# First-tile weight splitting reworked to handle two weight groups per pass, with its schedule, staging ring and semaphores

A Trainium2 kernel in raw Bass, reviewed for correctness before it was run.

## The reference

~~~python
import numpy as np
import jax
import jax.numpy as jnp
def _softmax(x, axis=-1):
    return jax.nn.softmax(x, axis=axis)
def _gelu(x):
    return jax.nn.gelu(x, approximate=True)
def _silu(x):
    return jax.nn.silu(x)
def _sigmoid(x):
    return jax.nn.sigmoid(x)
def _layernorm(x, axis=-1, eps=1e-05):
    m = jnp.mean(x, axis=axis, keepdims=True)
    v = jnp.var(x, axis=axis, keepdims=True)
    return (x - m) / jnp.sqrt(v + eps)
def _scatter_add(tgt, idx, src, axis=0):
    return tgt.at[idx].add(src)
def _segment_sum(src, seg, n):
    return jax.ops.segment_sum(src, seg, n)
kernel_name = 'mk_dlrm_tower_d1_rec_r8_fc21fe'
def setup_inputs(seed: int=0):
    np.random.seed(seed)
    _w = jnp.asarray
    def _rec_inputs():
        import jax
        import jax.numpy as jnp
        _tk = jax.random.key(seed)
        dense_ctx = jax.random.normal(jax.random.fold_in(_tk, 190), (2048, 16), jnp.float32)
        ids = jnp.stack([jax.random.randint(jax.random.fold_in(_tk, 200 + f), (2048,), 0, v, jnp.int32) for f, v in enumerate([1250, 1250, 1250, 1250, 125000, 125000, 125000, 1250, 1250, 1250, 12500, 1250, 12500, 1000, 1000, 1000, 12500, 1250, 1250, 1250, 12500, 12500, 1250, 1000, 1000, 1250, 1000, 1250, 12500, 1000, 1000, 1000])], axis=1)
        tbl_0 = 0.05 * jax.random.normal(jax.random.fold_in(_tk, 500 + 0), (1250, 64), jnp.float32)
        tbl_1 = 0.05 * jax.random.normal(jax.random.fold_in(_tk, 500 + 1), (1250, 64), jnp.float32)
        tbl_2 = 0.05 * jax.random.normal(jax.random.fold_in(_tk, 500 + 2), (1250, 64), jnp.float32)
        tbl_3 = 0.05 * jax.random.normal(jax.random.fold_in(_tk, 500 + 3), (1250, 64), jnp.float32)
        tbl_4 = 0.05 * jax.random.normal(jax.random.fold_in(_tk, 500 + 4), (125000, 64), jnp.float32)
        tbl_5 = 0.05 * jax.random.normal(jax.random.fold_in(_tk, 500 + 5), (125000, 64), jnp.float32)
        tbl_6 = 0.05 * jax.random.normal(jax.random.fold_in(_tk, 500 + 6), (125000, 64), jnp.float32)
        tbl_7 = 0.05 * jax.random.normal(jax.random.fold_in(_tk, 500 + 7), (1250, 64), jnp.float32)
        tbl_8 = 0.05 * jax.random.normal(jax.random.fold_in(_tk, 500 + 8), (1250, 64), jnp.float32)
        tbl_9 = 0.05 * jax.random.normal(jax.random.fold_in(_tk, 500 + 9), (1250, 64), jnp.float32)
        tbl_10 = 0.05 * jax.random.normal(jax.random.fold_in(_tk, 500 + 10), (12500, 64), jnp.float32)
        tbl_11 = 0.05 * jax.random.normal(jax.random.fold_in(_tk, 500 + 11), (1250, 64), jnp.float32)
        tbl_12 = 0.05 * jax.random.normal(jax.random.fold_in(_tk, 500 + 12), (12500, 64), jnp.float32)
        tbl_13 = 0.05 * jax.random.normal(jax.random.fold_in(_tk, 500 + 13), (1000, 64), jnp.float32)
        tbl_14 = 0.05 * jax.random.normal(jax.random.fold_in(_tk, 500 + 14), (1000, 64), jnp.float32)
        tbl_15 = 0.05 * jax.random.normal(jax.random.fold_in(_tk, 500 + 15), (1000, 64), jnp.float32)
        tbl_16 = 0.05 * jax.random.normal(jax.random.fold_in(_tk, 500 + 16), (12500, 64), jnp.float32)
        tbl_17 = 0.05 * jax.random.normal(jax.random.fold_in(_tk, 500 + 17), (1250, 64), jnp.float32)
        tbl_18 = 0.05 * jax.random.normal(jax.random.fold_in(_tk, 500 + 18), (1250, 64), jnp.float32)
        tbl_19 = 0.05 * jax.random.normal(jax.random.fold_in(_tk, 500 + 19), (1250, 64), jnp.float32)
        tbl_20 = 0.05 * jax.random.normal(jax.random.fold_in(_tk, 500 + 20), (12500, 64), jnp.float32)
        tbl_21 = 0.05 * jax.random.normal(jax.random.fold_in(_tk, 500 + 21), (12500, 64), jnp.float32)
        tbl_22 = 0.05 * jax.random.normal(jax.random.fold_in(_tk, 500 + 22), (1250, 64), jnp.float32)
        tbl_23 = 0.05 * jax.random.normal(jax.random.fold_in(_tk, 500 + 23), (1000, 64), jnp.float32)
        tbl_24 = 0.05 * jax.random.normal(jax.random.fold_in(_tk, 500 + 24), (1000, 64), jnp.float32)
        tbl_25 = 0.05 * jax.random.normal(jax.random.fold_in(_tk, 500 + 25), (1250, 64), jnp.float32)
        tbl_26 = 0.05 * jax.random.normal(jax.random.fold_in(_tk, 500 + 26), (1000, 64), jnp.float32)
        tbl_27 = 0.05 * jax.random.normal(jax.random.fold_in(_tk, 500 + 27), (1250, 64), jnp.float32)
        tbl_28 = 0.05 * jax.random.normal(jax.random.fold_in(_tk, 500 + 28), (12500, 64), jnp.float32)
        tbl_29 = 0.05 * jax.random.normal(jax.random.fold_in(_tk, 500 + 29), (1000, 64), jnp.float32)
        tbl_30 = 0.05 * jax.random.normal(jax.random.fold_in(_tk, 500 + 30), (1000, 64), jnp.float32)
        tbl_31 = 0.05 * jax.random.normal(jax.random.fold_in(_tk, 500 + 31), (1000, 64), jnp.float32)
        _rk = jax.random.fold_in(_tk, 7)
        W_top1 = 0.0441942 * jax.random.normal(jax.random.fold_in(_tk, 801), (512, 512), jnp.float32)
        W_top2 = 0.0441942 * jax.random.normal(jax.random.fold_in(_tk, 802), (512, 256), jnp.float32)
        W_top3 = 0.0625 * jax.random.normal(jax.random.fold_in(_tk, 803), (256, 1), jnp.float32)
        b_top1 = jnp.zeros((512,), jnp.float32)
        b_top2 = jnp.zeros((256,), jnp.float32)
        return (dense_ctx, ids, tbl_0, tbl_1, tbl_2, tbl_3, tbl_4, tbl_5, tbl_6, tbl_7, tbl_8, tbl_9, tbl_10, tbl_11, tbl_12, tbl_13, tbl_14, tbl_15, tbl_16, tbl_17, tbl_18, tbl_19, tbl_20, tbl_21, tbl_22, tbl_23, tbl_24, tbl_25, tbl_26, tbl_27, tbl_28, tbl_29, tbl_30, tbl_31, W_top1, b_top1, W_top2, b_top2, W_top3)
    dense_ctx, ids, tbl_0, tbl_1, tbl_2, tbl_3, tbl_4, tbl_5, tbl_6, tbl_7, tbl_8, tbl_9, tbl_10, tbl_11, tbl_12, tbl_13, tbl_14, tbl_15, tbl_16, tbl_17, tbl_18, tbl_19, tbl_20, tbl_21, tbl_22, tbl_23, tbl_24, tbl_25, tbl_26, tbl_27, tbl_28, tbl_29, tbl_30, tbl_31, W_top1, b_top1, W_top2, b_top2, W_top3 = _rec_inputs()
    def _L0_rec_setup():
        import jax, jax.numpy as jnp
        import numpy as np
        FIELDS = 32
        EMBED = 64
        BATCH = 1024
        PAIR = FIELDS * (FIELDS - 1) // 2
        def _pair_ids(fields):
            pairs = np.array([(i, j) for i in range(fields - 1) for j in range(i + 1, fields)], dtype=np.int32)
            return (jnp.asarray(pairs[:, 0]), jnp.asarray(pairs[:, 1]))
        key = jax.random.key(seed)
        k1, k2 = jax.random.split(key)
        inputs = jax.random.normal(k1, (BATCH, FIELDS, EMBED), dtype=jnp.float32)
        w = 0.05 * jax.random.normal(k2, (PAIR, EMBED, EMBED), dtype=jnp.float32)
        return {'inputs': inputs, 'w': w}
    _L0_rec_all = _L0_rec_setup()
    _L0_rec_in = {k: v for k, v in _L0_rec_all.items() if k in ('w',)}
    del _L0_rec_all
    return {'dense_ctx': dense_ctx, 'ids': ids, 'tbl_0': tbl_0, 'tbl_1': tbl_1, 'tbl_2': tbl_2, 'tbl_3': tbl_3, 'tbl_4': tbl_4, 'tbl_5': tbl_5, 'tbl_6': tbl_6, 'tbl_7': tbl_7, 'tbl_8': tbl_8, 'tbl_9': tbl_9, 'tbl_10': tbl_10, 'tbl_11': tbl_11, 'tbl_12': tbl_12, 'tbl_13': tbl_13, 'tbl_14': tbl_14, 'tbl_15': tbl_15, 'tbl_16': tbl_16, 'tbl_17': tbl_17, 'tbl_18': tbl_18, 'tbl_19': tbl_19, 'tbl_20': tbl_20, 'tbl_21': tbl_21, 'tbl_22': tbl_22, 'tbl_23': tbl_23, 'tbl_24': tbl_24, 'tbl_25': tbl_25, 'tbl_26': tbl_26, 'tbl_27': tbl_27, 'tbl_28': tbl_28, 'tbl_29': tbl_29, 'tbl_30': tbl_30, 'tbl_31': tbl_31, 'W_top1': W_top1, 'b_top1': b_top1, 'W_top2': W_top2, 'b_top2': b_top2, 'W_top3': W_top3, 'L0_rec_w': _L0_rec_in['w']}
def reference(dense_ctx, ids, tbl_0, tbl_1, tbl_2, tbl_3, tbl_4, tbl_5, tbl_6, tbl_7, tbl_8, tbl_9, tbl_10, tbl_11, tbl_12, tbl_13, tbl_14, tbl_15, tbl_16, tbl_17, tbl_18, tbl_19, tbl_20, tbl_21, tbl_22, tbl_23, tbl_24, tbl_25, tbl_26, tbl_27, tbl_28, tbl_29, tbl_30, tbl_31, W_top1, b_top1, W_top2, b_top2, W_top3, L0_rec_w):
    import jax
    import jax.numpy as jnp
    def _L0_rec_ref(inputs, w):
        import jax, jax.numpy as jnp
        import numpy as np
        FIELDS = 32
        EMBED = 64
        BATCH = 1024
        PAIR = FIELDS * (FIELDS - 1) // 2
        def _pair_ids(fields):
            pairs = np.array([(i, j) for i in range(fields - 1) for j in range(i + 1, fields)], dtype=np.int32)
            return (jnp.asarray(pairs[:, 0]), jnp.asarray(pairs[:, 1]))
        ids_x, ids_y = _pair_ids(FIELDS)
        p = inputs[:, ids_x, :]
        q = inputs[:, ids_y, :]
        pw = jnp.einsum('bpi,pij->bpj', p, w)
        out = jnp.einsum('bpj,bpj->bp', pw, q)
        return out
    e = jnp.stack([tbl_0[ids[:, 0]], tbl_1[ids[:, 1]], tbl_2[ids[:, 2]], tbl_3[ids[:, 3]], tbl_4[ids[:, 4]], tbl_5[ids[:, 5]], tbl_6[ids[:, 6]], tbl_7[ids[:, 7]], tbl_8[ids[:, 8]], tbl_9[ids[:, 9]], tbl_10[ids[:, 10]], tbl_11[ids[:, 11]], tbl_12[ids[:, 12]], tbl_13[ids[:, 13]], tbl_14[ids[:, 14]], tbl_15[ids[:, 15]], tbl_16[ids[:, 16]], tbl_17[ids[:, 17]], tbl_18[ids[:, 18]], tbl_19[ids[:, 19]], tbl_20[ids[:, 20]], tbl_21[ids[:, 21]], tbl_22[ids[:, 22]], tbl_23[ids[:, 23]], tbl_24[ids[:, 24]], tbl_25[ids[:, 25]], tbl_26[ids[:, 26]], tbl_27[ids[:, 27]], tbl_28[ids[:, 28]], tbl_29[ids[:, 29]], tbl_30[ids[:, 30]], tbl_31[ids[:, 31]]], axis=1)
    z = _L0_rec_ref(e, L0_rec_w)
    z = z.reshape(z.shape[0], -1)
    h = jnp.concatenate([z, dense_ctx], axis=1)
    h = jnp.maximum(h @ W_top1 + b_top1, 0.0)
    h = jnp.maximum(h @ W_top2 + b_top2, 0.0)
    y = h @ W_top3
    return y
_drawn_inputs = setup_inputs
def setup_inputs(seed=0):
    import zlib
    import numpy as np
    out = dict(_drawn_inputs(seed))
    spreads = {'b_top1': (0.0, 0.1), 'b_top2': (0.0, 0.1)}
    factors = {'tbl_0': 6.428,
     'tbl_1': 5.987,
     'tbl_2': 5.677,
     'tbl_3': 5.661,
     'tbl_4': 4.81,
     'tbl_5': 6.151,
     'tbl_6': 5.598,
     'tbl_7': 4.816,
     'tbl_8': 5.653,
     'tbl_9': 5.574,
     'tbl_10': 5.534,
     'tbl_11': 5.337,
     'tbl_12': 5.454,
     'tbl_13': 5.104,
     'tbl_14': 5.908,
     'tbl_15': 5.651,
     'tbl_16': 5.072,
     'tbl_17': 5.806,
     'tbl_18': 5.055,
     'tbl_19': 5.652,
     'tbl_20': 5.228,
     'tbl_21': 5.394,
     'tbl_22': 5.702,
     'tbl_23': 5.869,
     'tbl_24': 5.743,
     'tbl_25': 5.311,
     'tbl_26': 5.656,
     'tbl_27': 5.656,
     'tbl_28': 5.833,
     'tbl_29': 5.615,
     'tbl_30': 5.514,
     'tbl_31': 6.085}
    for name, (base, spread) in spreads.items():
        noise = np.random.default_rng([zlib.crc32(name.encode()), seed]).standard_normal(out[name].shape)
        drawn = base * np.exp(spread * noise) if base else spread * noise
        out[name] = jnp.asarray(drawn.astype(out[name].dtype))
    for name, factor in factors.items():
        out[name] = (out[name] * factor).astype(out[name].dtype)
    return out
~~~

## The kernel before

This version passed the check below.

~~~python
from contextlib import ExitStack
import concourse.bass as bass
import numpy as np
from concourse import mybir
FIELDS, EMBED, BATCH, DENSE = 32, 64, 2048, 16
H1, H2 = 512, 256
P = 128
TB = 512
TILES = BATCH // TB
BLOCKS = TB // P
TWINS = FIELDS // 2
def pair_row(i, j):
    return i * (2 * FIELDS - i - 1) // 2 + j - i - 1
def chunk_order():
    chunks = []
    for i in range(FIELDS - 2, -1, -1):
        chunks += [("twin", i, m) for m in range(i // 2 + 1, TWINS)]
        if i % 4 == 0:
            chunks.append(("odd", i, i // 4))
    return chunks
CHUNKS = chunk_order()
STEP = 4
STEPS = len(CHUNKS) // STEP
UNITS = len(CHUNKS) // 2
SLOTS = 32 // 2
ZBANKS = 4
TWIN_CHUNKS = [c for c in CHUNKS if c[0] == "twin"]
ODD = FIELDS // 4
LAG = 2
WG = 8
WGROUPS = len(TWIN_CHUNKS) // WG
WCOLS = WG * P
MLP = H1 // P + H2 // P + 1
def chunk_pairs(chunk):
    kind, i, m = chunk
    if kind == "twin":
        return [(i, 2 * m), (i, 2 * m + 1)]
    return [(4 * m, 4 * m + 1), (4 * m + 2, 4 * m + 3)]
def z_row(c, half):
    bank, step, group = c // (STEP * SLOTS), c % (STEP * SLOTS) // STEP, c % STEP
    return bank * P + 32 * group + 2 * step + half
def dense_row(d):
    return (ZBANKS - 1) * P + 32 * (d // 4) + 28 + d % 4
GATHER_RING, MOV_RING, W_RING, RAW_RING, PROD_RING = 8, 6, 8, 3, 6
W_AHEAD = 3
def tile_schedule(first):
    group_end = {}
    seen = 0
    for c, chunk in enumerate(CHUNKS):
        if chunk[0] == "twin":
            seen += 1
            if seen % WG == 0:
                group_end[seen // WG - 1] = c // STEP
    def arrives(k):
        return 2.9 * (k + 1) + 2.7
    if first:
        ev = [("W", 0), ("W", 1), ("T", 0), ("W", 2), ("W", 3), ("W", 4), ("T", 1), ("W", 5), ("W", 6), ("T", 2)]
    else:
        ev = [("W", 0), ("W", 1), ("W", 2), ("T", 0), ("R",), ("Z", ZBANKS - 1), ("T", 1), ("M", 0), ("T", 2),
              ("M", 1)]
    next_t, next_m, next_w, clock = 3, 2, 7 if first else W_AHEAD, arrives(2) + 1.5
    for t in range(STEPS):
        lowest = min(i for _, i, _ in CHUNKS[STEP * t:STEP * t + STEP])
        needed = (FIELDS - 1 - lowest) // 2
        while next_t < TWINS and (
                next_t <= needed or first and clock >= arrives(next_t) and next_t <= needed + 1
                or not first and lowest <= (35 if next_t <= 6 else 33) - 2 * next_t):
            if next_t == needed:
                clock = max(clock, arrives(next_t) + 2.2)
            ev.append(("T", next_t))
            next_t += 1
        ev.append(("S", t))
        clock += 1
        while next_w < WGROUPS and (next_w - W_AHEAD < 0 or group_end[next_w - W_AHEAD] <= t if not first else
                                    next_w < W_RING or group_end[next_w - W_RING] <= t - 1):
            ev.append(("W", next_w))
            next_w += 1
        if next_m < MLP:
            ev.append(("M", next_m))
            next_m += 1
        if t == MLP:
            ev.append(("D",))
        if t >= SLOTS and (t - LAG) % SLOTS == SLOTS - 1:
            ev.append(("Z", t // SLOTS - 1))
    return ev
CHUNK_OF_ODD = {m: c for c, (kind, _, m) in enumerate(CHUNKS) if kind == "odd"}
TWIN_INDEX = {c: n for n, c in enumerate(c for c, x in enumerate(CHUNKS) if x[0] == "twin")}
def last_unit_of_source(i):
    mine = [c for c, (kind, a, m) in enumerate(CHUNKS) if a == i or (kind == "odd" and i == 4 * m + 2)]
    return max(mine) // 2
def last_unit_of_group(g):
    return max(c for c, n in TWIN_INDEX.items() if n // WG == g) // 2
def mov_slot(i):
    return (FIELDS - 2 - i) % MOV_RING
def mov_uses(i):
    slot = mov_slot(i)
    per = len(range(slot, FIELDS - 1, MOV_RING))
    return per, (FIELDS - 2 - i) // MOV_RING + 1
def w_uses(g):
    return len(range(g % W_RING, WGROUPS, W_RING)), g // W_RING + 1
def tower_kernel(nc, ids, tables, dense, w_twin, w_odd, w1, b1, w2, b2, w3, out):
    fp32, f32r, i32 = mybir.dt.float32, mybir.dt.float32r, mybir.dt.int32
    ALU, ACT = mybir.AluOpType, mybir.ActivationFunctionType
    w_split = nc.dram_tensor("w_split", (WGROUPS, P, WCOLS), fp32, kind="Internal").ap()
    with ExitStack() as ctx:
        def sb(name, shape, dt=fp32):
            return ctx.enter_context(nc.sbuf_tensor(name, shape, dt))
        def ps(name, shape):
            return ctx.enter_context(nc.psum_tensor(name, shape, fp32))
        def sem(name):
            return ctx.enter_context(nc.semaphore(name))
        ids_sb = sb("ids_sb", [P, BLOCKS * FIELDS], i32)
        rows = sb("rows", [P, GATHER_RING, BLOCKS, P])
        vT = sb("vT", [P, TWINS, TB])
        v_odd = sb("v_odd", [P, 2, TB])
        halves = sb("halves", [P, 2, 2, TB], f32r)
        mov = sb("mov", [P, MOV_RING, 2, TB], f32r)
        w_raw = sb("w_raw", [EMBED, RAW_RING, WCOLS])
        w_ring = sb("w_ring", [P, W_RING, WCOLS], f32r)
        w_odd_raw = sb("w_odd_raw", [P, ODD, 2, EMBED])
        w_odd_sb = sb("w_odd_sb", [P, ODD, 3, EMBED], f32r)
        prod = sb("prod", [P, PROD_RING, 2, TB])
        sel = sb("sel", [P, SLOTS, 32])
        ident = sb("ident", [P, P])
        z_sb = sb("z_sb", [P, ZBANKS, TB])
        h1_sb = sb("h1_sb", [P, H1 // P, TB])
        h2_sb = sb("h2_sb", [P, H2 // P, TB])
        y_sb = sb("y_sb", [1, TB])
        w1_sb = sb("w1_sb", [P, ZBANKS, H1])
        w2_sb = sb("w2_sb", [P, H1 // P, H2])
        w3_sb = sb("w3_sb", [P, H2 // P])
        b1_sb = sb("b1_sb", [P, H1 // P])
        b2_sb = sb("b2_sb", [P, H2 // P])
        proj = [ps(f"proj{n}", [P, 2, TB]) for n in range(2)]
        z_ps = [ps(f"z_ps{n}", [P, TB]) for n in range(2)]
        turn_ps = ps("turn_ps", [P, TB])
        mlp_ps = ps("mlp_ps", [P, TB])
        s_passed = sem("waits_passed")
        s_ids = sem("ids_loaded")
        s_rows = [sem(f"rows_gathered{n}") for n in range(GATHER_RING)]
        s_ident = sem("ident_made")
        s_sel = sem("sel_made")
        s_par = sem("parameters_loaded")
        s_oraw = sem("w_odd_loaded")
        s_ohi = sem("w_odd_hi")
        s_olo = sem("w_odd_split")
        s_raw = [sem(f"w_raw_loaded{n}") for n in range(RAW_RING)]
        s_whi = sem("w_hi")
        s_wsp = sem("w_split_done")
        s_scr = [sem(f"w_stored{n}") for n in range(W_RING)]
        s_w = [sem(f"w_loaded{n}") for n in range(W_RING)]
        s_turn = sem("turned")
        s_vt = sem("vt_written")
        s_hi = sem("e_hi")
        s_lo = sem("e_lo")
        s_mov = [sem(f"mov_loaded{n}") for n in range(MOV_RING)]
        s_vodd = [sem(f"v_odd_loaded{n}") for n in range(2)]
        s_proj = sem("projected")
        s_prod = sem("multiplied")
        s_red = sem("reduced")
        s_z = sem("z_copied")
        s_dense = sem("dense_loaded")
        s_tower = sem("tower_summed")
        s_act = sem("tower_activated")
        s_out = sem("out_stored")
        block = ctx.enter_context(nc.Block())
        def wait(eng, s, tile, per_tile, count):
            value = tile * per_tile + count
            if not isinstance(tile, int) or value > 0:
                eng.wait_ge(s, value)
            if not isinstance(tile, int) and eng in alone:
                eng.sem_inc(s_passed, 1)
        alone = []
        def over_tiles(eng, body):
            body(0)
            with eng.Fori(1, TILES) as tile:
                body(tile)
        @block.gpsimd
        def _(pool):
            alone.append(pool)
            pool.memset(ident[:, :], 0.0).then_inc(s_ident, 1)
            pool.wait_ge(s_ident, 1)
            pool.affine_select(out=ident[:, :], in_=ident[:, :], compare_op=ALU.not_equal, fill=1.0,
                               base=0, pattern=[[-1, P]], channel_multiplier=1).then_inc(s_ident, 1)
            def body(tile):
                for n in range(GATHER_RING):
                    wait(pool, s_rows[n], tile, 2 * 128, 0)
                pool.dma_start(ids_sb[:, :], ids[tile, :, :]).then_inc(s_ids, 16)
                wait(pool, s_ids, tile, 16, 16)
                for k in range(TWINS):
                    wait(pool, s_turn, tile, TWINS, k - GATHER_RING + 1)
                    for blk in range(BLOCKS):
                        for half in range(2):
                            field = 2 * (TWINS - 1 - k) + half
                            at = blk * FIELDS + field
                            pool.indirect_dma_start(
                                rows[:, k % GATHER_RING, blk, half * EMBED:(half + 1) * EMBED], None,
                                tables[field],
                                bass.IndirectOffsetOnAxis(ap=ids_sb[:, at:at + 1], axis=0),
                            ).then_inc(s_rows[k % GATHER_RING], 16)
            over_tiles(pool, body)
        @block.sync
        def _(sp):
            alone.append(sp)
            def load_raw(g):
                if g >= RAW_RING:
                    sp.wait_ge(s_wsp, g - RAW_RING + 1)
                sp.dma_start(w_raw[:, g % RAW_RING, :], w_twin[g, :, :]).then_inc(s_raw[g % RAW_RING], 16)
            def store_split(g):
                sp.wait_ge(s_wsp, g + 1)
                sp.dma_start(w_split[g, :, :], w_ring[:, g % W_RING, :].bitcast(fp32)).then_inc(s_scr[g % W_RING], 16)
            def weights(tile, g):
                if isinstance(tile, int):
                    for n in (range(RAW_RING) if g == 0 else [g + RAW_RING - 1]):
                        if n < WGROUPS:
                            load_raw(n)
                    if g:
                        store_split(g - 1)
                    return
                before = g - W_RING if g >= W_RING else max(range(g % W_RING, WGROUPS, W_RING))
                wait(sp, s_proj, tile, UNITS, last_unit_of_group(before) + 1 - (UNITS if g < W_RING else 0))
                sp.wait_ge(s_scr[g % W_RING], 16 * w_uses(g)[1])
                sp.dma_start(w_ring[:, g % W_RING, :].bitcast(fp32), w_split[g, :, :]).then_inc(s_w[g % W_RING], 16)
            def sources(tile, k):
                m = TWINS - 1 - k
                wait(sp, s_lo, tile, TWINS, k + 1)
                for i in (2 * m + 1, 2 * m):
                    if i == FIELDS - 1:
                        continue
                    before = i + MOV_RING
                    if before <= FIELDS - 2:
                        wait(sp, s_proj, tile, UNITS, last_unit_of_source(before) + 1)
                    else:
                        before = min(x for x in range(FIELDS - 1) if mov_slot(x) == mov_slot(i))
                        wait(sp, s_proj, tile, UNITS, last_unit_of_source(before) + 1 - UNITS)
                    src = halves[(i % 2) * EMBED:(i % 2 + 1) * EMBED, k % 2, :, :].bitcast(fp32)
                    for half in range(2):
                        sp.dma_start(mov[half * EMBED:(half + 1) * EMBED, mov_slot(i), :, :].bitcast(fp32),
                                     src).then_inc(s_mov[mov_slot(i)], 16)
                if m % 2 == 0:
                    g = m // 2
                    wait(sp, s_vt, tile, TWINS, k + 1)
                    if g + 2 < ODD:
                        wait(sp, s_prod, tile, UNITS, CHUNK_OF_ODD[g + 2] // 2 + 1)
                    else:
                        wait(sp, s_prod, tile, UNITS, CHUNK_OF_ODD[g % 2] // 2 + 1 - UNITS)
                    for half in range(2):
                        sp.dma_start(v_odd[half * EMBED:(half + 1) * EMBED, g % 2, :],
                                     vT[EMBED:P, m + half, :]).then_inc(s_vodd[g % 2], 16)
            def dense_rows(tile):
                wait(sp, s_tower, tile, MLP, H1 // P - MLP)
                for q in range(4):
                    sp.dma_start(z_sb[32 * q + 28:32 * q + 32, ZBANKS - 1, :],
                                 dense[tile, 4 * q:4 * q + 4, :]).then_inc(s_dense, 16)
            def result(tile):
                wait(sp, s_act, tile, MLP, 1)
                sp.dma_start(out[tile - 1, :, :], y_sb[:, :]).then_inc(s_out, 16)
            def body(tile):
                first = isinstance(tile, int)
                for ev in tile_schedule(first):
                    if ev[0] == "W":
                        weights(tile, ev[1])
                    elif ev[0] == "T":
                        sources(tile, ev[1])
                    elif ev[0] == "D":
                        dense_rows(tile)
                    elif ev == ("M", MLP - 1) and not first:
                        result(tile)
                if first:
                    store_split(WGROUPS - 1)
            over_tiles(sp, body)
            result(TILES)
            sp.wait_ge(s_out, 16 * TILES + 16)
        @block.scalar
        def _(act):
            for half in range(2):
                act.dma_start(w_odd_raw[half * EMBED:(half + 1) * EMBED, :, :, :], w_odd).then_inc(s_oraw, 16)
            act.sem_inc(s_act, 1)
            act.sem_inc(s_out, 16)
            act.wait_ge(s_oraw, 32)
            act.wait_ge(s_ohi, 1)
            act.activation(w_odd_sb[:, :, 0:3:2, :], w_odd_raw[:, :, :, :], ACT.Copy).then_inc(s_ohi, 1)
            def load_parameters():
                act.dma_start(w1_sb[:, :, :], w1).then_inc(s_par, 16)
                act.dma_start(w2_sb[:, :, :], w2).then_inc(s_par, 16)
                act.dma_start(w3_sb[:, :], w3).then_inc(s_par, 16)
                act.dma_start(b1_sb[:, :], b1).then_inc(s_par, 16)
                act.dma_start(b2_sb[:, :], b2).then_inc(s_par, 16)
            def weights_hi(g):
                act.wait_ge(s_raw[g % RAW_RING], 16 * (g // RAW_RING + 1))
                if g >= W_RING:
                    act.wait_ge(s_proj, last_unit_of_group(g - W_RING) + 1)
                    act.wait_ge(s_scr[g % W_RING], 16 * (g // W_RING))
                act.activation(w_ring[0:EMBED, g % W_RING, :], w_raw[:, g % RAW_RING, :], ACT.Copy).then_inc(s_whi, 1)
            def turned(tile, k):
                m = TWINS - 1 - k
                wait(act, s_turn, tile, TWINS, k + 1)
                if k == 0:
                    wait(act, s_prod, tile, UNITS, 0)
                act.activation(vT[:, m, :], turn_ps[:, :], ACT.Copy).then_inc(s_vt, 1)
                before = m + 2 if k >= 2 else 1 - k
                for i in (2 * before, 2 * before + 1):
                    if i < FIELDS - 1:
                        per, use = mov_uses(i)
                        wait(act, s_mov[mov_slot(i)], tile, 32 * per, 32 * (use if k >= 2 else use - per))
                act.activation(halves[:, k % 2, 0, :], turn_ps[:, :], ACT.Copy).then_inc(s_hi, 1)
            def tower(tile, n, banks):
                mlp_ps = banks[n % len(banks)]
                wait(act, s_tower, tile, MLP, n + 1 - MLP)
                if n < H1 // P:
                    act.activation(h1_sb[:, n, :], mlp_ps[:, :], ACT.Relu,
                                   bias=b1_sb[:, n:n + 1]).then_inc(s_act, 1)
                elif n < MLP - 1:
                    c = n - H1 // P
                    act.activation(h2_sb[:, c, :], mlp_ps[:, :], ACT.Relu,
                                   bias=b2_sb[:, c:c + 1]).then_inc(s_act, 1)
                else:
                    wait(act, s_out, tile, 16, 0)
                    act.activation(y_sb[:, :], mlp_ps[0:1, :], ACT.Copy).then_inc(s_act, 1)
            def z_copy(tile, G):
                wait(act, s_red, tile, STEPS, SLOTS * (G + 1) if G < ZBANKS - 1 else 0)
                if G < ZBANKS - 1:
                    act.activation(z_sb[:, G, :], z_ps[G % 2][:, :], ACT.Copy).then_inc(s_z, 1)
                    return
                for q in range(4):
                    part = slice(32 * q, 32 * q + 28)
                    last = act.activation(z_sb[part, G, :], z_ps[G % 2][part, :], ACT.Copy)
                last.then_inc(s_z, 1)
            def body(tile):
                first = isinstance(tile, int)
                for ev in tile_schedule(first):
                    if ev[0] == "W" and first:
                        weights_hi(ev[1])
                    elif ev[0] == "T":
                        turned(tile, ev[1])
                        if first and ev[1] == TWINS - 1:
                            load_parameters()
                    elif ev[0] == "M" and not first:
                        tower(tile, ev[1], [mlp_ps])
                    elif ev[0] == "Z" and not (first and ev[1] == ZBANKS - 1):
                        z_copy(tile, ev[1])
                if first:
                    act.wait_ge(s_par, 80)
            over_tiles(act, body)
            z_copy(TILES, ZBANKS - 1)
            for n in range(MLP):
                tower(TILES, n, [mlp_ps, turn_ps])
        @block.vector
        def _(dve):
            dve.memset(w_odd_sb[:, :, :, :].bitcast(fp32), 0.0).then_inc(s_ohi, 1)
            dve.memset(sel[:, :, :], 0.0).then_inc(s_sel, 1)
            dve.wait_ge(s_sel, 1)
            flat = sel[:, :, :].rearrange("p s c -> p (s c)")
            for half in range(2):
                last = 34 * (SLOTS - 1) + half
                dve.memset(flat[half * EMBED:(half + 1) * EMBED, half:last + 1:34], 1.0).then_inc(s_sel, 1)
            dve.wait_ge(s_ohi, 2)
            dve.tensor_tensor(w_odd_sb[EMBED:P, :, 0:3:2, :], w_odd_raw[EMBED:P, :, :, :],
                              w_odd_sb[EMBED:P, :, 0:3:2, :].bitcast(fp32), ALU.subtract).then_inc(s_olo, 1)
            def weights_lo(g):
                dve.wait_ge(s_whi, g + 1)
                dve.tensor_tensor(w_ring[EMBED:P, g % W_RING, :], w_raw[:, g % RAW_RING, :],
                                  w_ring[0:EMBED, g % W_RING, :].bitcast(fp32), ALU.subtract).then_inc(s_wsp, 1)
            def lo(tile, k):
                wait(dve, s_vt, tile, TWINS, k + 1)
                wait(dve, s_hi, tile, TWINS, k + 1)
                dve.tensor_tensor(halves[:, k % 2, 1, :], vT[:, TWINS - 1 - k, :],
                                  halves[:, k % 2, 0, :].bitcast(fp32), ALU.subtract).then_inc(s_lo, 1)
            def multiply(tile, u):
                a, b = CHUNKS[2 * u], CHUNKS[2 * u + 1]
                wait(dve, s_proj, tile, UNITS, u + 1)
                before = u - PROD_RING if u >= PROD_RING else max(range(u, UNITS, PROD_RING)) - UNITS
                wait(dve, s_red, tile, STEPS, before // 2 + 1)
                if a[0] == b[0] == "twin" and a[2] < b[2]:
                    dve.tensor_tensor(prod[:, u % PROD_RING, :, :], proj[u % 2][:, :, :],
                                      vT[:, a[2]:b[2] + 1:b[2] - a[2], :], ALU.mult).then_inc(s_prod, 1)
                    return
                for n, (kind, _, m) in enumerate((a, b)):
                    if kind == "odd":
                        wait(dve, s_vodd[m % 2], tile, 32 * ODD // 2, 32 * ((ODD - 1 - m) // 2 + 1))
                    target = vT[:, m, :] if kind == "twin" else v_odd[:, m % 2, :]
                    last = dve.tensor_tensor(prod[:, u % PROD_RING, n, :], proj[u % 2][:, n, :], target, ALU.mult)
                last.then_inc(s_prod, 1)
            def body(tile):
                first = isinstance(tile, int)
                for ev in tile_schedule(first):
                    if ev[0] == "W" and first:
                        weights_lo(ev[1])
                    elif ev[0] == "T":
                        lo(tile, ev[1])
                    elif ev[0] == "S":
                        multiply(tile, 2 * ev[1])
                        multiply(tile, 2 * ev[1] + 1)
            over_tiles(dve, body)
        @block.tensor
        def _(pe):
            pe.wait_ge(s_ident, 2)
            pe.wait_ge(s_sel, 3)
            pe.wait_ge(s_olo, 1)
            def turn(tile, k):
                wait(pe, s_rows[k % GATHER_RING], tile, 2 * 128, 128 * (k // GATHER_RING + 1))
                wait(pe, s_hi, tile, TWINS, k)
                for blk in range(BLOCKS):
                    last = pe.transpose(turn_ps[:, blk * P:(blk + 1) * P],
                                        rows[:, k % GATHER_RING, blk, :], ident[:, :])
                last.then_inc(s_turn, 1)
            def weights_ready(tile, g):
                if isinstance(tile, int):
                    pe.wait_ge(s_wsp, g + 1)
                else:
                    per, use = w_uses(g)
                    wait(pe, s_w[g % W_RING], tile, 16 * per, 16 * (use - per))
            def source_ready(tile, i):
                per, use = mov_uses(i)
                wait(pe, s_mov[mov_slot(i)], tile, 32 * per, 32 * use)
            def project(tile, u):
                wait(pe, s_prod, tile, UNITS, u - 1)
                for n in range(2):
                    c = 2 * u + n
                    kind, i, m = CHUNKS[c]
                    if kind == "twin":
                        w = TWIN_INDEX[c]
                        if w % WG == 0:
                            weights_ready(tile, w // WG)
                        if m == i // 2 + 1:
                            source_ready(tile, i)
                        wt = w_ring[:, (w // WG) % W_RING, (w % WG) * P:(w % WG + 1) * P]
                        parts = [(wt, i)]
                    else:
                        if m == ODD - 1:
                            source_ready(tile, i + 2)
                        wo = w_odd_sb[:, m, :, :].rearrange("p a l -> p (a l)")
                        parts = [(wo[:, 0:P], i), (wo[:, EMBED:EMBED + P], i + 2)]
                    passes = [(wt, src, part) for wt, src in parts for part in range(2)]
                    for x, (wt, src, part) in enumerate(passes):
                        last = pe.matmul(proj[u % 2][:, n, :], lhsT=wt, rhs=mov[:, mov_slot(src), part, :],
                                         start=(x == 0), stop=(x == len(passes) - 1))
                last.then_inc(s_proj, 1)
            def reduce(tile, t, ago=0):
                bank, slot = t // SLOTS, t % SLOTS
                wait(pe, s_prod, tile, UNITS, 2 * t + 2 - ago * UNITS)
                if slot == 0:
                    wait(pe, s_z, tile, ZBANKS, bank - 1)
                for q in range(STEP):
                    last = pe.matmul(z_ps[bank % 2][32 * q:32 * q + 32, :], lhsT=sel[:, slot, :],
                                     rhs=prod[:, (2 * t + q // 2) % PROD_RING, q % 2, :],
                                     start=(slot == 0), stop=(slot == SLOTS - 1 or t == STEPS - 1))
                last.then_inc(s_red, 1)
            def last_reductions(tile):
                for t in range(STEPS - LAG, STEPS):
                    reduce(tile, t, ago=1)
            def tower(tile, n, banks):
                mlp_ps = banks[n % len(banks)]
                if len(banks) > 1 and n == H1 // P + H2 // P:
                    wait(pe, s_act, tile, MLP, n + 1 - MLP)
                wait(pe, s_act, tile, MLP, n + 2 - len(banks) - MLP)
                if n == 0:
                    pe.wait_ge(s_par, 80)
                    wait(pe, s_z, tile, ZBANKS, -1)
                if n < H1 // P:
                    for G in range(ZBANKS):
                        if n == 0 and G == ZBANKS - 1:
                            wait(pe, s_z, tile, ZBANKS, 0)
                            wait(pe, s_dense, tile, 64, 0)
                        last = pe.matmul(mlp_ps[:, :], lhsT=w1_sb[:, G, n * P:(n + 1) * P], rhs=z_sb[:, G, :],
                                         start=(G == 0), stop=(G == ZBANKS - 1))
                elif n < MLP - 1:
                    c = n - H1 // P
                    for G in range(H1 // P):
                        if len(banks) > 1 and c == 0:
                            wait(pe, s_act, tile, MLP, G + 2 - MLP)
                        last = pe.matmul(mlp_ps[:, :], lhsT=w2_sb[:, G, c * P:(c + 1) * P], rhs=h1_sb[:, G, :],
                                         start=(G == 0), stop=(G == H1 // P - 1))
                else:
                    for G in range(H2 // P):
                        last = pe.matmul(mlp_ps[0:1, :], lhsT=w3_sb[:, G:G + 1], rhs=h2_sb[:, G, :],
                                         start=(G == 0), stop=(G == H2 // P - 1))
                last.then_inc(s_tower, 1)
            def body(tile):
                first = isinstance(tile, int)
                for ev in tile_schedule(first):
                    if ev[0] == "T":
                        turn(tile, ev[1])
                    elif ev[0] == "M" and not first:
                        tower(tile, ev[1], [mlp_ps])
                    elif ev[0] == "S":
                        project(tile, 2 * ev[1])
                        if ev[1] >= LAG:
                            reduce(tile, ev[1] - LAG)
                        project(tile, 2 * ev[1] + 1)
                    elif ev[0] == "R" and not first:
                        last_reductions(tile)
            over_tiles(pe, body)
            last_reductions(TILES)
            for n in range(MLP):
                tower(TILES, n, [mlp_ps, turn_ps])
def kernel(**inputs):
    import concourse.bacc as bacc
    from concourse.bass_utils import run_bass_kernel_spmd
    a = {k: np.asarray(v) for k, v in inputs.items()}
    twin_rows = np.array([[pair_row(*p) for p in chunk_pairs(c)] for c in TWIN_CHUNKS])
    odd_rows = np.array([[pair_row(*p) for p in chunk_pairs(CHUNKS[CHUNK_OF_ODD[g]])] for g in range(ODD)])
    z_rows = np.zeros(ZBANKS * P, np.int64)
    for c, chunk in enumerate(CHUNKS):
        for half, p in enumerate(chunk_pairs(chunk)):
            z_rows[z_row(c, half)] = pair_row(*p)
    for d in range(DENSE):
        z_rows[dense_row(d)] = FIELDS * (FIELDS - 1) // 2 + d
    w = a["L0_rec_w"]
    arrays = {
        "ids": a["ids"].reshape(TILES, BLOCKS, P, FIELDS).transpose(0, 2, 1, 3).reshape(TILES, P, BLOCKS * FIELDS),
        "dense": a["dense_ctx"].reshape(TILES, TB, DENSE).transpose(0, 2, 1),
        "w_twin": w[twin_rows].reshape(WGROUPS, WG, 2, EMBED, EMBED).transpose(0, 3, 1, 2, 4)
                  .reshape(WGROUPS, EMBED, WCOLS),
        "w_odd": w[odd_rows].transpose(2, 0, 1, 3),
        "w1": a["W_top1"][z_rows].reshape(ZBANKS, P, H1).transpose(1, 0, 2),
        "b1": a["b_top1"].reshape(H1 // P, P).T,
        "w2": a["W_top2"].reshape(H1 // P, P, H2).transpose(1, 0, 2),
        "b2": a["b_top2"].reshape(H2 // P, P).T,
        "w3": a["W_top3"].reshape(H2 // P, P).T,
    }
    arrays |= {f"tbl_{f}": a[f"tbl_{f}"] for f in range(FIELDS)}
    arrays = {k: np.ascontiguousarray(v) for k, v in arrays.items()}
    nc = bacc.Bacc("TRN2", target_bir_lowering=False, num_devices=1)
    ap = {k: nc.dram_tensor(k, v.shape, mybir.dt.from_np(v.dtype), kind="ExternalInput").ap()
          for k, v in arrays.items()}
    out = nc.dram_tensor("out", (TILES, 1, TB), mybir.dt.float32, kind="ExternalOutput").ap()
    tower_kernel(nc, ap["ids"], [ap[f"tbl_{f}"] for f in range(FIELDS)], ap["dense"], ap["w_twin"], ap["w_odd"],
                 ap["w1"], ap["b1"], ap["w2"], ap["b2"], ap["w3"], out)
    r = run_bass_kernel_spmd(nc, [arrays], core_ids=[0])
    return r.results[0]["out"].reshape(BATCH, 1)
~~~

## The change

In the first batch tile the twin weights are split into a rounded high part and a low remainder. The old code did this one 64-partition group at a time; the new code loads two groups as one 128-partition block, so the ScalarE rounding and the VectorE subtraction use every lane. Two ScalarE copies then move the quarters that landed in the wrong place, so each ring slot again holds high rows over low rows. The schedule gains begin, finish and store events ("P", "Q", "K") so that the placing copies run after other work.

~~~diff
--- before.py
+++ after.py
@@ -28,8 +28,9 @@
 ODD = FIELDS // 4
 LAG = 2
 WG = 8
 WGROUPS = len(TWIN_CHUNKS) // WG
+SPLITS = WGROUPS // 2
 WCOLS = WG * P
 MLP = H1 // P + H2 // P + 1
 def chunk_pairs(chunk):
     kind, i, m = chunk
@@ -40,9 +41,9 @@
     bank, step, group = c // (STEP * SLOTS), c % (STEP * SLOTS) // STEP, c % STEP
     return bank * P + 32 * group + 2 * step + half
 def dense_row(d):
     return (ZBANKS - 1) * P + 32 * (d // 4) + 28 + d % 4
-GATHER_RING, MOV_RING, W_RING, RAW_RING, PROD_RING = 8, 6, 8, 3, 6
+GATHER_RING, MOV_RING, W_RING, RAW_RING, PROD_RING = 8, 6, 8, 2, 6
 W_AHEAD = 3
 def tile_schedule(first):
     group_end = {}
     seen = 0
@@ -53,13 +54,14 @@
                 group_end[seen // WG - 1] = c // STEP
     def arrives(k):
         return 2.9 * (k + 1) + 2.7
     if first:
-        ev = [("W", 0), ("W", 1), ("T", 0), ("W", 2), ("W", 3), ("W", 4), ("T", 1), ("W", 5), ("W", 6), ("T", 2)]
+        ev = [("P", 0), ("T", 0), ("Q", 0), ("K", 0), ("K", 1), ("P", 1), ("T", 1), ("Q", 1), ("K", 2), ("K", 3),
+              ("P", 2), ("T", 2), ("Q", 2), ("K", 4), ("K", 5)]
     else:
         ev = [("W", 0), ("W", 1), ("W", 2), ("T", 0), ("R",), ("Z", ZBANKS - 1), ("T", 1), ("M", 0), ("T", 2),
               ("M", 1)]
-    next_t, next_m, next_w, clock = 3, 2, 7 if first else W_AHEAD, arrives(2) + 1.5
+    next_t, next_m, next_w, next_p, begun, clock = 3, 2, W_AHEAD, 3, None, arrives(2) + 1.5
     for t in range(STEPS):
         lowest = min(i for _, i, _ in CHUNKS[STEP * t:STEP * t + STEP])
         needed = (FIELDS - 1 - lowest) // 2
         while next_t < TWINS and (
@@ -70,12 +72,18 @@
             ev.append(("T", next_t))
             next_t += 1
         ev.append(("S", t))
         clock += 1
-        while next_w < WGROUPS and (next_w - W_AHEAD < 0 or group_end[next_w - W_AHEAD] <= t if not first else
-                                    next_w < W_RING or group_end[next_w - W_RING] <= t - 1):
-            ev.append(("W", next_w))
-            next_w += 1
+        if not first:
+            while next_w < WGROUPS and group_end[next_w - W_AHEAD] <= t:
+                ev.append(("W", next_w))
+                next_w += 1
+        elif begun is not None:
+            ev += [("Q", begun), ("K", 2 * begun), ("K", 2 * begun + 1)]
+            begun = None
+        elif next_p < SPLITS and (2 * next_p < W_RING or group_end[2 * next_p + 1 - W_RING] <= t - 1):
+            ev.append(("P", next_p))
+            next_p, begun = next_p + 1, next_p
         if next_m < MLP:
             ev.append(("M", next_m))
             next_m += 1
         if t == MLP:
@@ -114,9 +122,9 @@
         vT = sb("vT", [P, TWINS, TB])
         v_odd = sb("v_odd", [P, 2, TB])
         halves = sb("halves", [P, 2, 2, TB], f32r)
         mov = sb("mov", [P, MOV_RING, 2, TB], f32r)
-        w_raw = sb("w_raw", [EMBED, RAW_RING, WCOLS])
+        w_raw = sb("w_raw", [P, RAW_RING, WCOLS])
         w_ring = sb("w_ring", [P, W_RING, WCOLS], f32r)
         w_odd_raw = sb("w_odd_raw", [P, ODD, 2, EMBED])
         w_odd_sb = sb("w_odd_sb", [P, ODD, 3, EMBED], f32r)
         prod = sb("prod", [P, PROD_RING, 2, TB])
@@ -145,8 +153,10 @@
         s_ohi = sem("w_odd_hi")
         s_olo = sem("w_odd_split")
         s_raw = [sem(f"w_raw_loaded{n}") for n in range(RAW_RING)]
         s_whi = sem("w_hi")
+        s_wlo = sem("w_lo")
+        s_lomoved = sem("w_lo_moved")
         s_wsp = sem("w_split_done")
         s_scr = [sem(f"w_stored{n}") for n in range(W_RING)]
         s_w = [sem(f"w_loaded{n}") for n in range(W_RING)]
         s_turn = sem("turned")
@@ -201,23 +211,17 @@
             over_tiles(pool, body)
         @block.sync
         def _(sp):
             alone.append(sp)
-            def load_raw(g):
-                if g >= RAW_RING:
-                    sp.wait_ge(s_wsp, g - RAW_RING + 1)
-                sp.dma_start(w_raw[:, g % RAW_RING, :], w_twin[g, :, :]).then_inc(s_raw[g % RAW_RING], 16)
+            def load_raw(j):
+                if j >= RAW_RING:
+                    sp.wait_ge(s_wsp, j - RAW_RING + 1)
+                sp.dma_start(w_raw[:, j % RAW_RING, :], w_twin[2 * j:2 * j + 2, :, :]
+                             .rearrange("g k c -> (g k) c")).then_inc(s_raw[j % RAW_RING], 16)
             def store_split(g):
-                sp.wait_ge(s_wsp, g + 1)
+                sp.wait_ge(s_wsp, g // 2 + 1)
                 sp.dma_start(w_split[g, :, :], w_ring[:, g % W_RING, :].bitcast(fp32)).then_inc(s_scr[g % W_RING], 16)
             def weights(tile, g):
-                if isinstance(tile, int):
-                    for n in (range(RAW_RING) if g == 0 else [g + RAW_RING - 1]):
-                        if n < WGROUPS:
-                            load_raw(n)
-                    if g:
-                        store_split(g - 1)
-                    return
                 before = g - W_RING if g >= W_RING else max(range(g % W_RING, WGROUPS, W_RING))
                 wait(sp, s_proj, tile, UNITS, last_unit_of_group(before) + 1 - (UNITS if g < W_RING else 0))
                 sp.wait_ge(s_scr[g % W_RING], 16 * w_uses(g)[1])
                 sp.dma_start(w_ring[:, g % W_RING, :].bitcast(fp32), w_split[g, :, :]).then_inc(s_w[g % W_RING], 16)
@@ -257,18 +261,23 @@
                 sp.dma_start(out[tile - 1, :, :], y_sb[:, :]).then_inc(s_out, 16)
             def body(tile):
                 first = isinstance(tile, int)
                 for ev in tile_schedule(first):
-                    if ev[0] == "W":
+                    if ev[0] == "W" and not first:
                         weights(tile, ev[1])
+                    elif ev[0] == "P":
+                        for j in (range(RAW_RING) if ev[1] == 0 else ()):
+                            load_raw(j)
+                    elif ev[0] == "K":
+                        store_split(ev[1])
+                    elif ev[0] == "Q" and ev[1] + RAW_RING < SPLITS:
+                        load_raw(ev[1] + RAW_RING)
                     elif ev[0] == "T":
                         sources(tile, ev[1])
                     elif ev[0] == "D":
                         dense_rows(tile)
                     elif ev == ("M", MLP - 1) and not first:
                         result(tile)
-                if first:
-                    store_split(WGROUPS - 1)
             over_tiles(sp, body)
             result(TILES)
             sp.wait_ge(s_out, 16 * TILES + 16)
         @block.scalar
@@ -285,14 +294,23 @@
                 act.dma_start(w2_sb[:, :, :], w2).then_inc(s_par, 16)
                 act.dma_start(w3_sb[:, :], w3).then_inc(s_par, 16)
                 act.dma_start(b1_sb[:, :], b1).then_inc(s_par, 16)
                 act.dma_start(b2_sb[:, :], b2).then_inc(s_par, 16)
-            def weights_hi(g):
-                act.wait_ge(s_raw[g % RAW_RING], 16 * (g // RAW_RING + 1))
-                if g >= W_RING:
-                    act.wait_ge(s_proj, last_unit_of_group(g - W_RING) + 1)
-                    act.wait_ge(s_scr[g % W_RING], 16 * (g // W_RING))
-                act.activation(w_ring[0:EMBED, g % W_RING, :], w_raw[:, g % RAW_RING, :], ACT.Copy).then_inc(s_whi, 1)
+            def weights_hi(j):
+                even, odd = 2 * j, 2 * j + 1
+                act.wait_ge(s_raw[j % RAW_RING], 16 * (j // RAW_RING + 1))
+                if even >= W_RING:
+                    act.wait_ge(s_proj, last_unit_of_group(odd - W_RING) + 1)
+                    for g in (even, odd):
+                        act.wait_ge(s_scr[g % W_RING], 16 * (g // W_RING))
+                act.activation(w_ring[:, even % W_RING, :], w_raw[:, j % RAW_RING, :], ACT.Copy).then_inc(s_whi, 1)
+            def weights_placed(j):
+                even, odd = 2 * j % W_RING, (2 * j + 1) % W_RING
+                act.wait_ge(s_wlo, j + 1)
+                act.activation(w_ring[EMBED:P, even, :], w_ring[0:EMBED, odd, :].bitcast(fp32),
+                               ACT.Copy).then_inc(s_lomoved, 1)
+                act.wait_ge(s_lomoved, j + 1)
+                act.activation(w_ring[0:EMBED, odd, :], w_raw[EMBED:P, j % RAW_RING, :], ACT.Copy).then_inc(s_wsp, 1)
             def turned(tile, k):
                 m = TWINS - 1 - k
                 wait(act, s_turn, tile, TWINS, k + 1)
                 if k == 0:
@@ -328,10 +346,12 @@
                 last.then_inc(s_z, 1)
             def body(tile):
                 first = isinstance(tile, int)
                 for ev in tile_schedule(first):
-                    if ev[0] == "W" and first:
+                    if ev[0] == "P":
                         weights_hi(ev[1])
+                    elif ev[0] == "Q":
+                        weights_placed(ev[1])
                     elif ev[0] == "T":
                         turned(tile, ev[1])
                         if first and ev[1] == TWINS - 1:
                             load_parameters()
@@ -356,12 +376,12 @@
                 dve.memset(flat[half * EMBED:(half + 1) * EMBED, half:last + 1:34], 1.0).then_inc(s_sel, 1)
             dve.wait_ge(s_ohi, 2)
             dve.tensor_tensor(w_odd_sb[EMBED:P, :, 0:3:2, :], w_odd_raw[EMBED:P, :, :, :],
                               w_odd_sb[EMBED:P, :, 0:3:2, :].bitcast(fp32), ALU.subtract).then_inc(s_olo, 1)
-            def weights_lo(g):
-                dve.wait_ge(s_whi, g + 1)
-                dve.tensor_tensor(w_ring[EMBED:P, g % W_RING, :], w_raw[:, g % RAW_RING, :],
-                                  w_ring[0:EMBED, g % W_RING, :].bitcast(fp32), ALU.subtract).then_inc(s_wsp, 1)
+            def weights_lo(j):
+                dve.wait_ge(s_whi, j + 1)
+                dve.tensor_tensor(w_ring[:, (2 * j + 1) % W_RING, :], w_raw[:, j % RAW_RING, :],
+                                  w_ring[:, 2 * j % W_RING, :].bitcast(fp32), ALU.subtract).then_inc(s_wlo, 1)
             def lo(tile, k):
                 wait(dve, s_vt, tile, TWINS, k + 1)
                 wait(dve, s_hi, tile, TWINS, k + 1)
                 dve.tensor_tensor(halves[:, k % 2, 1, :], vT[:, TWINS - 1 - k, :],
@@ -383,9 +403,9 @@
                 last.then_inc(s_prod, 1)
             def body(tile):
                 first = isinstance(tile, int)
                 for ev in tile_schedule(first):
-                    if ev[0] == "W" and first:
+                    if ev[0] == "P":
                         weights_lo(ev[1])
                     elif ev[0] == "T":
                         lo(tile, ev[1])
                     elif ev[0] == "S":
@@ -405,9 +425,9 @@
                                         rows[:, k % GATHER_RING, blk, :], ident[:, :])
                 last.then_inc(s_turn, 1)
             def weights_ready(tile, g):
                 if isinstance(tile, int):
-                    pe.wait_ge(s_wsp, g + 1)
+                    pe.wait_ge(s_wsp, g // 2 + 1)
                 else:
                     per, use = w_uses(g)
                     wait(pe, s_w[g % W_RING], tile, 16 * per, 16 * (use - per))
             def source_ready(tile, i):
~~~

## The check

The check is the build for the chip, then a run in the instruction-level simulator with its race detector on. The run must end, and the outputs must be finite and agree with the reference within bounds. The ways it can end:

A. it passes
B. a data race: two accesses to the same memory (SBUF, PSUM or DRAM) that nothing orders, a PSUM bank conflict among them
C. a semaphore race: a wait that different increments can meet, or an increment or clear that is not ordered with a wait and can change what the wait sees
D. deadlock or hang: instructions wait on each other for ever, whether the build finds the cycle, the simulator stops, or the run times out
E. NaN or inf turns up in an output or on the way
F. wrong values: finite, but they differ from the reference by more than the check allows
G. a read of memory that was never written or still holds another tile's data, or an access out of bounds
H. the build refuses the kernel: no space, an operand or instruction that the hardware rules do not allow, or a check of the builder such as low-precision accumulation
I. the chip stops the program with an error

## The review, before the run

**Data layout.** `load_raw(j)` puts group 2j on partitions 0–63 and group 2j+1 on 64–127. `"g k c -> (g k) c"` merges contiguous dimensions, giving [128, 1024] on both sides.
- `weights_hi` leaves hi(even) over hi(odd) in the even slot.
- `weights_lo` leaves lo(even) over lo(odd) in the odd slot.
- The first copy in `weights_placed` moves lo(even) to `w_ring[EMBED:P, even, :]`. The second rebuilds hi(odd) in `w_ring[0:EMBED, odd, :]` from raw.

Both slots end as hi over lo, as `project` expects. Re-rounding an already rounded low part changes nothing. No byte is read before it is written.

**Order inside a pair.** The chain is `s_raw`, `s_whi`, `s_wlo`, `s_lomoved`, `s_wsp`.
- Overwriting hi(odd) in the even slot is safe because VectorE has read it before `s_wlo`.
- The second copy overwrites what the first one reads, and `act.wait_ge(s_lomoved, j + 1)` separates them.
- `s_wsp` therefore covers both copies and the VectorE write. PE and `store_split` wait for `g // 2 + 1`, which is the right pair.

**`w_raw`, two slots.** `load_raw(j)` waits for `s_wsp >= j - 1`, so pair j-2 has finished its last raw read. That read is in the second copy. Only one load per `s_raw` semaphore is in flight, and the wait `16 * (j // RAW_RING + 1)` matches.

**`w_ring` reuse.** A pair never straddles a multiple of 8. ScalarE waits for `last_unit_of_group(odd - W_RING) + 1`, the later of the two groups, and for both `s_scr` counts. VectorE's write to the odd slot inherits this through `s_whi`. At that wait exactly g // 8 stores have been issued on the semaphore, so no later store can satisfy it.

**Schedule.** There are 240 twin chunks, 30 groups, 15 pairs and 62 steps.
- Pairs 0–2 come before step 0, and P3 follows S0.
- P4 to P14 fall at steps 5, 9, 13, 17, 21, 26, 30, 34, 38, 42 and 46, each with its Q one step later.
- Q14, K28 and K29 land at step 47, so nothing is stranded and dropping the trailing `store_split(WGROUPS - 1)` is safe.
- First uses of pairs 4, 5, 6, … are steps 17, 21, 25, … up to 57 for pair 14. Each Q is at least ten steps ahead.

**Deadlock.** All engines but GpSimd walk one event list.
- P waits on earlier projections, on stores from Q(j-4)'s K events, and on a load issued at Q(j-2) or P0.
- Q waits on the same pair's P. SP's wait in Q is met by ScalarE in the same Q.
- `T`, `Z`, `M` and `D` placement relative to `S` is unchanged.

No dependency points forward.

**Later tiles.** `next_w` starts at `W_AHEAD`, so dropping `next_w - W_AHEAD < 0` changes nothing. P, Q and K never appear there.

**Least trust.** Tile 1's reload of slots 0–7 waits for `16 * w_uses(g)[1]`, which is 16. That does not count the slot's last tile-0 store, such as group 24 from slot 0. The earlier passing version had the same wait on the same SP queue. Slot 5's final store is now issued by step 47 instead of after step 61, while slot 5's reload still waits for 124 projections. The margin does not shrink.

**Build.** SBUF comes to about 195 KiB per partition, 4 KiB less than before. There is one semaphore more in net. `weights_lo` starts both SBUF inputs at partition 0, which meets the same-quadrant rule in the Trainium skill's "VectorE: DVE Perf Modes". ScalarE now copies between partition halves, 64 lanes between starts 0 and 64. The old VectorE split made the same 0-to-64 shift, and no rule seen forbids it on ScalarE. Outputs that feed matmuls are still written as `f32r`.

Chances: A 0.92, B 0.03, C 0.01, D 0.01, E 0.005, F 0.01, G 0.005, H 0.01, I 0.

Forecast: A.

## The result

The version passed the check.

## An earlier try

An earlier version of this change failed with a data race:

~~~text
RaceCondition: Single-core race (core 0)
WRITE(w_split) without proper synchronization with prior op WRITE(w_split) that updates w_stored5 to 64, but this WRITE only waited on w_stored5 >= 48. Both are SDMA packets (numbered per (queue, engine) ring, over the whole run, in the order their producers registered them): prior is packets on HWDGE queue of SP (qSPDynamicHW) engines 0,1,2,3,4,5,6,7,8,9,10,11,12,13,14,15 (#126 on engine 0); current is packets on HWDGE queue of SP (qSPDynamicHW) engines 0,1,2,3,4,5,6,7,8,9,10,11,12,13,14,15 (#127 on engine 0): same ring (engine 0), but no packet from #126 up to (not including) #127 carries DM [cut]
Prior Instruction I-1159 :  SP DMACopy wait:S[w_split_done]>=15 out=[dt.float32@w_split_set+3801088:[[1024, 128], [1, 1024]]] in=[dt.float32@w_ring_set+5120:[[8192, 128], [1, 1024]]] queue=qSPDynamicHW mode=Copy oob_is_err=True cce_op=AluOpType.bypass single_packet=False ant_dge_precooked=True  update:S[w_stored5]+=16
[cut]
~~~

From that version to this one:

~~~diff
--- before.py
+++ after.py
@@ -277,8 +277,6 @@
                         dense_rows(tile)
                     elif ev == ("M", MLP - 1) and not first:
                         result(tile)
-                if first:
-                    store_split(WGROUPS - 1)
             over_tiles(sp, body)
             result(TILES)
             sp.wait_ge(s_out, 16 * TILES + 16)
~~~

## Which parts matter

Each of these was run through the same check:

- the change without its part at lines 205 to 270 (from `def load_raw(g):`) of the kernel before: deadlocked ("DeadlockException: Deadlock detected! / simulate(): machine quiescent with 26 timeline(s) still parked — deadlock: /   core 0 I-1579: parked on SemWait { wait: SyncWait { sync_type: semaphore, id: 116, ant_name: Some("w_raw_loaded0"), wait_mode: sem_ge_imm, wait_value: Some(16), wait_reg: None }, receive_overhead_ns: 8 }")
- the change without its part at lines 289 to 334 (from `def weights_hi(g):`) of the kernel before: deadlocked ("DeadlockException: Deadlock detected! / simulate(): machine quiescent with 8 timeline(s) still parked — deadlock: /   core 0 I-1673: parked on SemWait { wait: SyncWait { sync_type: semaphore, id: 142, ant_name: Some("mov_loaded0"), wait_mode: sem_ge_imm, wait_value: Some(32), wait_reg: None }, receive_overhead_ns: 8 }")
- the change without its part at lines 360 to 409 (from `def weights_lo(g):`) of the kernel before: deadlocked ("DeadlockException: Deadlock detected! / simulate(): machine quiescent with 25 timeline(s) still parked — deadlock: /   core 0 I-1670: parked on SemWait { wait: SyncWait { sync_type: semaphore, id: 119, ant_name: Some("w_lo"), wait_mode: sem_ge_imm, wait_value: Some(1), wait_reg: None }, receive_overhead_ns: 8 }")

## Why

**Each group is stored exactly once; the earlier try decides this.** The only shown difference from that try is the trailing `store_split(WGROUPS - 1)`. The first-tile schedule already stores group 29 through its own "K" event. The tool text fits that group: offset 3801088 is 29 × 128 × 1024, and `w_split_done >= 15` is `g // 2 + 1` for g = 29.

Slot 5 takes groups 5, 13, 21 and 29, so that store raises `w_stored5` to 64. The trailing call wrote the same rows again. The last count known to it was 48, which is the value `act.wait_ge(s_scr[g % W_RING], 16 * (g // W_RING))` takes for group 29. Both writes carried the same group, but nothing ordered them, and the detector refused them. In this version each wait of this form passes after g // 8 stores have been issued on its semaphore and before the next is issued.

**Every engine with work in the new events handles them; the left-out runs decide this.** The first tile no longer emits "W", so an engine left with its old code does no splitting there.
- **SP.** ScalarE's `weights_hi(0)` at P0 waits for `w_raw_loaded0 >= 16`. The old SP code loads only on "W", so the load is never issued.
- **ScalarE.** By event order, VectorE's `weights_lo(0)` at P0 comes first and waits for `s_whi`, which nobody raises. SP's `sources` at T0 waits for the `lo(0)` behind it. ScalarE's `turned` at T2 then waits for `mov_loaded0 >= 32`, the load SP has not issued. PE cannot be that waiter, because it stops earlier on `s_wsp`.
- **VectorE.** ScalarE's `weights_placed(0)` at Q0 waits for `w_lo >= 1`, which the old code at P0 never raises. This part also holds PE's `weights_ready`. With `g + 1` it would ask for up to 30 while `s_wsp` stops at 15; that slip alone was not run.

**Reuse inside a pair rests on the code.** The even slot's upper half holds hi(odd) until VectorE has subtracted it, and `act.wait_ge(s_wlo, j + 1)` precedes the overwrite. The odd slot's lower half holds lo(even) until the first copy has moved it, and `act.wait_ge(s_lomoved, j + 1)` precedes the second copy. Without the first wait, the odd group's low part could be taken against the wrong rows. Without the second, the even group's low part could be lost. Neither slip was run.

**The staging ring.** `sp.wait_ge(s_wsp, j - RAW_RING + 1)` means pair j-2 has finished. Its last read of `w_raw` is the second placing copy, which raises `s_wsp`. Hanging the refill on `s_wlo` instead would free the slot too early; not run.

**The weight ring.** ScalarE waits for `last_unit_of_group(odd - W_RING) + 1`, the later group of the pair. For those projections VectorE is covered twice, through `s_whi` and by its own waits. P4 falls after S5, by which point VectorE's own `multiply` has waited for 12 projections, against the 9 that group 1 needs.

**What is not settled.** No run removes `s_wlo`, `s_lomoved` or the `s_scr` wait by itself. Tile 1 reloads slot 0 after waiting for `w_stored0 >= 16`, which does not count group 24's store. Both passing versions contain this wait, so the detector accepted the order. No run shows whether it rests on the shared SP ring or on another chain.

## On a chip

The Trainium skill's "DMA: Bandwidth & Descriptors" says that a later descriptor's completion guarantees only that an earlier one on the same engine and queue has finished reading, so ring order alone can cover tile 1's reload over a slot whose last store is not counted only if both use the same engines for the same partitions. Nothing shown tests ScalarE's new copies between partition halves on a chip, or the `f32r` rounding of the moved parts there.

## The review in hindsight

The forecast was right. The deciding step was to walk the one event list and place every pair: "Q14, K28 and K29 land at step 47, so nothing is stranded". That closes the missing-store doubt, and with it go the per-semaphore counts on `s_scr` and the chain `s_raw`, `s_whi`, `s_wlo`, `s_lomoved`, `s_wsp`.

The same step is worded too weakly. It says that dropping the trailing `store_split(WGROUPS - 1)` "is safe". The earlier try shows that the call could not stay as it was, because K29 already makes that store and a second one races with it. The review's own count of K29 was enough to show that the call was a second store.

The other weak place is "Least trust". The uncounted tile-0 store is closed by precedent and by "The margin does not shrink". That is a timing argument, while the question was which line or queue orders the reload after the store's read. The review does name "the same SP queue", but does not say what that queue guarantees.

## What to carry to other kernels

When work moves from one kind of schedule event to another, check that every engine with a part in that work handles the new event. Three left-out runs here ended in a deadlock behind an increment that was never issued. Then list each store with its index and look for leftover tail calls: a second write of the same group, with nothing ordering the two, is still a race. When one step now covers two items, recount every wait on that semaphore, as `g // 2 + 1` does here.
